# A change to a kernel

A Trainium2 kernel in Tile for eight cores. Each change is traced through the code before it is run; then its result is given, and at the end why.

## The inputs

From the reference program:

~~~python
kernel_name = 'mk_hybrid_d1_jaxref_r4_a5b6dc'
~~~

The reference program's inputs, by name, type and shape, before any split over the cores:

~~~text
L0_attn_a_x: bfloat16 [8, 512, 256]
L0_attn_a_w_qkv: bfloat16 [256, 768]
L0_attn_a_q_scale: bfloat16 [16]
L0_attn_a_k_scale: bfloat16 [16]
L0_attn_a_w_proj: bfloat16 [256, 256]
L0_attn_a_b_proj: bfloat16 [256]
L0_attn_b_W_in: bfloat16 [256, 1024]
L0_attn_b_K_conv: bfloat16 [4, 1, 512]
L0_attn_b_b_conv: bfloat16 [512]
L0_attn_b_W_x: bfloat16 [256, 96]
L0_attn_b_W_dt: bfloat16 [64, 512]
L0_attn_b_b_dt: bfloat16 [512]
L0_attn_b_A_log: bfloat16 [512, 16]
L0_attn_b_D: bfloat16 [512]
L0_attn_b_W_out: bfloat16 [512, 256]
L0_attn_b_b_out: bfloat16 [256]
L0_ffn_W1: bfloat16 [1024, 256]
L0_ffn_b1: bfloat16 [1024]
L0_ffn_W2: bfloat16 [256, 1024]
L0_ffn_b2: bfloat16 [256]
~~~

## The kernel

This version passes the check below. Parts that the changes do not touch are left out, as marked.

~~~python
import numpy as np
import ml_dtypes
from concourse import mybir
import concourse.bass as bass
F = mybir.dt.float32
B = mybir.dt.bfloat16
A = mybir.AluOpType
AF = mybir.ActivationFunctionType
AX = mybir.AxisListType
MB = [0, 126, 252, 378, 445, 512]
TILE_OF = [0, 1, 2, 3, 3]
NCH = 5
T = 512
CL = 44.0
SAFE = 10.0
T_IF = 2.9
P = dict(att=[33.8, 41.7, 51.7, 13.9], soft=[36.7, 4.2, 31.6, 23.1], thr=[1.0, 0, 0, 1.0], pv=5.5, pre=[45.1, 26.3, 35.7, 25.7], head=[24.1, 33.4,
    18.1, 31.6, 29.9], conv=[3, -3, 0.5, 0.5, -0.5], ea=21.2, expo=2.4, core=0.9, ysum=21.5, post=20.0, scan=40.0, tail=[34.2, 30.5, 32.2, 44.1, 21.9],
    tl=[0, 0, 0, 0], hb=[35.9, 26.9, 2.4, 38.7, 3.1], q1=13.2, q2=42.5, wk=27.3, q=27.4, da=28.6, alpha=0, flex=3, onv=[3, 0, 3, 3, 1], ab=[1, 1, 1, 0,
    0], rG=[1, 1, 1, 1, 1], y2=[1, 0, 1, 1], km=1, dx=[1, 1, 1, 0, 0], relu=44.1, dB=10.3)
def input_shard_spec():
    return {"L0_attn_a_x": (("core_a", "core_b", "hbm"), None, None)}
def _rope_tables():
    half = 8
    fr = 1.0 / 2500 ** (np.arange(half, dtype=np.float32) / half)
    ang = np.outer(np.arange(T, dtype=np.float32), fr).astype(np.float32)
    cos = np.cos(np.concatenate([ang, ang], -1))
    sin = np.sin(np.concatenate([ang, ang], -1))
    sin[:, :half] *= -1.0
    tab = np.stack([cos, sin], 1).astype(np.float32)
    return np.ascontiguousarray(tab.reshape(4, 128, 2, 16).transpose(1, 0, 2, 3))
def kernel(tc, ins, outs):
    nc = tc.nc
    out = outs[0]
    V, S, G, PE, SP = nc.vector, nc.scalar, nc.gpsimd, nc.tensor, nc.sync
    def g(n):
        hnd = ins["L0_" + n]
        return hnd[tuple([slice(None)] * len(hnd.shape))]
    rope_d = nc.inline_tensor(_rope_tables(), name="rope_tab")
    id_d = nc.inline_tensor(np.eye(128, dtype=ml_dtypes.bfloat16), name="ident_tab")
    with (
        tc.sbuf_pool(name="const", bufs=1) as cp,
        tc.sbuf_pool(name="work", bufs=2) as wp,
        tc.tile_pool(name="dram", bufs=1, space=bass.MemoryType.DRAM) as dp,
# ... lines 45 to 47 left out
    ):
        stp_cm = tc.sbuf_pool(name="setup", bufs=2)
        stp = stp_cm.__enter__()
        qks = cp.tile([128, 2, 16], B, name="qks")
        qk1 = cp.tile([1, 2, 16], B, name="qk1")
        S.dma_start(out=qk1[0:1, 0, :], in_=g("attn_a_q_scale").unsqueeze(0))
        SP.dma_start(out=qk1[0:1, 1, :], in_=g("attn_a_k_scale").unsqueeze(0))
        S.preload_act_table_set("natural_log_exp_and_others")
        class mp:
            @staticmethod
            def tile(*a, **k):
                return mp.p.tile(*a, **k)
        granted = {}
        class Bank:
            def __init__(self, kind, dt):
                b = granted[kind]
                pool = pX if kind == "X" else pM
                self.t = pool.tile([128, 512 if dt == F else 1024], dt, name=f"{kind.lower()}{b}")
                self.tok = (kind, b)
            def __getitem__(self, k):
                return self.t[k]
        def ps_x(dt=F):
            return Bank("X", dt)
        def ps_m(dt=F):
            return Bank("M", dt)
        U32 = mybir.dt.uint32
        xin = g("attn_a_x")
        x_t = cp.tile([128, 4, 256], B, name="x_t")
        for h2 in range(2):
            SP.dma_start(out=x_t[:, 2 * h2:2 * h2 + 2, :], in_=xin[0, 256 * h2:256 * h2 + 256, :].rearrange("(a p) d -> p a d", p=128))
        ident = cp.tile([128, 128], B, name="ident")
        S.dma_start(out=ident[:], in_=id_d[:, :])
        S.dma_start(out=qks[:, 0, :], in_=g("attn_a_q_scale").unsqueeze(0).to_broadcast([128, 16]))
        S.dma_start(out=qks[:, 1, :], in_=g("attn_a_k_scale").unsqueeze(0).to_broadcast([128, 16]))
        wqkv = stp.tile([128, 2, 768], B, name="wqkv", bufs=1)
        SP.dma_start(out=wqkv[:], in_=g("attn_a_w_qkv").rearrange("(a p) d -> p a d", p=128))
        rope = cp.tile([128, 4, 2, 16], F, name="rope")
        SP.dma_start(out=rope[:], in_=rope_d[:, :, :, :])
        W1r = stp.tile([128, 8, 256], B, name="W1r", bufs=1)
        SP.dma_start(out=W1r[:], in_=g("ffn_W1").rearrange("(a p) d -> p a d", p=128))
        W2r = stp.tile([128, 2, 1024], B, name="W2r", bufs=1)
        SP.dma_start(out=W2r[:], in_=g("ffn_W2").rearrange("(a p) d -> p a d", p=128))
        Alog = cp.tile([128, 4, 16], B, name="Alog")
        SP.dma_start(out=Alog[:], in_=g("attn_b_A_log").rearrange("(a p) n -> p a n", p=128))
        rows = cp.tile([128, 2304], B, name="rows")
        Wp = cp.tile([128, 2, 256], B, name="Wp")
        SP.dma_start(out=Wp[:], in_=g("attn_a_w_proj").rearrange("(a p) d -> p a d", p=128))
        Win = cp.tile([128, 2, 1024], B, name="Win")
        WK = cp.tile([128, 4, 2, 512], B, name="WK")
        Wx = cp.tile([128, 2, 128], B, name="Wx")
        WxB = cp.tile([128, 2, 16], B, name="WxB")
        Wdt = cp.tile([128, 512], B, name="Wdt")
        Dv = cp.tile([128, 4], B, name="Dv")
        Wout = cp.tile([128, 4, 256], B, name="Wout")
        ones = cp.tile([128, 128], B, name="ones")
        V.memset(ones[:], 1.0)
        twos = cp.tile([128, 128], B, name="twos")
        V.memset(twos[:], 2.0)
        nones = cp.tile([128, 128], B, name="nones")
        V.memset(nones[:], -1.0)
        epsl = cp.tile([128, 1], F, name="epsl")
        V.memset(epsl[:], 1e-5)
        epsq = cp.tile([128, 1], F, name="epsq")
        V.memset(epsq[:], 16e-6)
        b1col = cp.tile([128, 1], F, name="b1col")
        V.memset(b1col[:], 0.0)
        V.memset(b1col[64:65, :], 1.0)
        kT = cp.tile([128, 4, T], B, name="kT")
        qTm = [cp.tile([128, 4, 4, 128], B, name=f"qTm{i}") for i in range(2)]
        V.memset(qTm[0][:].bitcast(U32), 0)
        vA = cp.tile([128, 4, 16, 17], B, name="vA")
        qk32 = []
        for i in range(4):
            t = stp.tile([128, 2, 16, 32], B, name=f"qk32_{i}", bufs=1)
# ... lines 122 to 127 left out
        orow = cp.tile([128, 128], B, name="orow")
# ... lines 129 to 148 left out
        tok = {}
        events = {}
# ... lines 151 to 154 left out
        def pcopy(dst, src):
            if pick[0] == "V":
                V.tensor_copy(dst, src)
            else:
                S.copy(dst, src)
        def op(e, dur, acq=(), rel=(), pr=None, lat=0.17):
            return ("op", e, dur, acq, rel, pr, lat)
        def spawn(gen, pr, t=None):
            ch = Ch()
            ch.g, ch.pr, ch.t, ch.req = gen, pr, (cur[0] if t is None else t), None
            chains.append(ch)
            advance(ch)
        cur = [0.0]
        def ev(name):
            events[name] = cur[0]
        def advance(ch):
            save = cur[0]
            cur[0] = ch.t
            while True:
                r = next(ch.g, None)
                if r is None:
                    chains.remove(ch)
                    ch.req = None
                elif r[0] == "P":
                    ch.pr = r[1]
                    continue
                elif r[0] == "T":
                    ch.t += r[1]
                    cur[0] = ch.t
                    continue
                else:
                    ch.req = r
                break
            cur[0] = save
        def pe(cols):
            return cols * 0.00052
        def run():
            while chains:
                moved = True
                while moved:
                    moved = False
                    for ch in list(chains):
                        if ch.req[0] == "wait" and ch.req[1] in events:
                            ch.t = max(ch.t, events[ch.req[1]])
                            advance(ch)
# ... lines 200 to 243 left out
                advance(ch)
        def res(name, n):
            tok[name] = [(0.0, i) for i in range(n)]
        for nm, n in (("X", 4), ("Bs", 2), ("M", 3), ("Y", 1), ("pT", 4), ("ar", 6), ("h", 3), ("cm", 4), ("ffn", 2), ("hd", 1), ("sq", 1), ("rv", 2), ("rg", 2)):
            res(nm, n)
        def ln_chain(x_ap, xn_ap, L):
            st = wp.tile([128, 6], F, name="st", bufs=6)
            mv = wp.tile([128, 2], F, name="mv", bufs=6)
            rs = wp.tile([128, 1], F, name="rs", bufs=6)
            yield op("V", 0.34)
            V.bn_stats(st[0:L, :], x_ap)
            yield op("V", 0.08)
            V.bn_aggr(mv[0:L, :], st[0:L, :])
            yield op("A", 0.19)
            S.activation(rs[0:L, :], mv[0:L, 1:2], AF.Ln, bias=epsl[0:L, :])
            yield op("A", 0.1)
            S.activation(rs[0:L, :], rs[0:L, :], AF.Exp, scale=-0.5)
            yield op("V", 0.3)
            V.tensor_scalar(xn_ap, x_ap, mv[0:L, 0:1], rs[0:L, :], op0=A.subtract, op1=A.mult)
        def tr_chain(xn, L, dst_ap, tpool="M", eng="A"):
            yield op("E", pe(256), acq=[tpool])
            pt = ps_m(B) if tpool == "M" else ps_x(B)
            for kk in range(2):
                PE.transpose(pt[:, kk * 128:kk * 128 + L], xn[0:L, kk * 128:(kk + 1) * 128], ident[0:L, 0:L])
            yield op(eng, 0.27, rel=[pt.tok])
            pcopy(dst_ap, pt[:, 0:256].rearrange("p (a b) -> p a b", a=2)[:, :, 0:L])
        tab = cp.tile([128, 2, 2, 4, 16], B, name="tab")
        def tab_chain():
            yield ("T", 6.2)
            for qk in (1, 0):
                sc = 1.0 if qk == 0 else 4.0
                sw = lambda lo, hi: qks[:, qk, lo:hi].unsqueeze(1).to_broadcast([128, 4, hi - lo])
                yield op("V", 0.36)
                V.scalar_tensor_tensor(tab[:, 0, qk], rope[:, :, 0, :], sc, sw(0, 16), op0=A.mult, op1=A.mult)
                V.scalar_tensor_tensor(tab[:, 1, qk, :, 0:8], rope[:, :, 1, 0:8], sc, sw(8, 16), op0=A.mult, op1=A.mult)
                V.scalar_tensor_tensor(tab[:, 1, qk, :, 8:16], rope[:, :, 1, 8:16], sc, sw(0, 8), op0=A.mult, op1=A.mult)
                ev(f"tab{qk}")
        rqs = {}
        def qkv_chain(tt):
            yield ("T", 2.3 if tt < 2 else 3.0)
            xn = stp.tile([128, 256], B, name="xn0", bufs=4)
            yield from ln_chain(x_t[:, tt, :], xn[:], 128)
            xnT = stp.tile([128, 2, 128], B, name="xnT0", bufs=4)
# ... lines 287 to 291 left out
            def vcopy():
                yield op("A", 0.27, rel=[pv.tok], pr=8)
                S.copy(vA[:, tt, :, 0:16], pv[:, 0:256].rearrange("p (a b) -> p a b", b=16))
                ev(f"v{tt}")
# ... lines 296 to 302 left out
            sq = stp.tile([128, 32, 16], F, name="sq", bufs=1)
            S.activation(sq[:].rearrange("p a b -> p (a b)"), pq[:], AF.Square)
            yield op("V", 0.6, rel=["sq"])
            ss = stp.tile([128, 32], F, name="ss", bufs=4)
# ... lines 307 to 310 left out
            rq = stp.tile([128, 32], B, name="rq", bufs=4)
            S.activation(rq[:], ss[:], AF.Exp, scale=-0.5)
            qc = None
            if tt:
                yield op("A", 0.27, pr=7)
                qc = stp.tile([128, 256], B, name="qc", bufs=3)
# ... lines 317 to 324 left out
        def rope_chain(tt, i, eng, relq):
            E = V if eng == "V" else G
# ... lines 327 to 333 left out
            qn = stp.tile([128, 16, 16], B, name="qn" + sfx)
            t1 = stp.tile([128, 16, 16], B, name="t1" + sfx)
            t2 = stp.tile([128, 16, 16], B, name="t2" + sfx)
# ... lines 337 to 349 left out
            if i:
                yield op("A", 0.48, rel=[pt.tok])
                S.copy(kT[:, :, ts], pv)
                ev(f"k{tt}")
            elif tt == 0:
                yield op("A", 0.96)
                for j in (0, 2):
                    S.copy(qTm[0][32 * j:32 * j + 32, :, j, :], pv[32 * j:32 * j + 32])
                yield op("V", 0.67, rel=[pt.tok])
                for j in (1, 3):
                    V.tensor_copy(qTm[0][32 * j:32 * j + 32, :, j, :], pv[32 * j:32 * j + 32])
            else:
                yield op("V", 0.34, rel=[pt.tok])
                qT = stp.tile([128, 4, 128], B, name="qT")
                V.tensor_copy(qT[:], pv)
                for j in range(4):
                    SP.dma_start(out=qTm[tt % 2][32 * j:32 * j + 32, :, j, :], in_=qT[32 * j:32 * j + 32])
                yield ("T", 3.2)
        def true_max():
            scr = mp.tile([128, 16, 126], B, name="Cb", bufs=3)
# ... lines 370 to 375 left out
            def py(dt=F):
                return pY.tile([128, 512 if dt == F else 1024], dt, name="y")
# ... lines 378 to 421 left out
        smax = cp.tile([128, 4], F, name="smax")
        sflag = cp.tile([128, 1], mybir.dt.int32, name="sflag")
        def flag_chain():
            yield ("T", 1.9)
            yield op("V", 0.5)
            V.tensor_reduce(smax[0:1, 0:2], qk1[0:1], axis=AX.X, op=A.max, apply_absolute_value=True)
            V.tensor_tensor(smax[0:1, 2:3], smax[0:1, 0:1], smax[0:1, 1:2], op=A.mult)
            V.tensor_scalar(sflag[0:1], smax[0:1, 2:3], SAFE, None, op0=A.is_gt)
        guard_at = [T_IF]
        def guard():
            unsafe = nc.values_load(sflag[0:1, 0:1], min_val=0, max_val=1)
            with tc.If(unsafe > 0):
                true_max()
            for e in free:
                free[e] = max(free[e], T_IF + 0.6)
        def q_chain():
            yield ("wait", "q0")
            for tt in range(1, 4):
                if tt >= 2:
                    yield ("wait", f"att{tt - 2}")
                yield from rope_chain(tt, 0, "G", None)
                ev(f"q{tt}")
        W1T = cp.tile([128, 2, 8, 128], B, name="W1T")
        W2T = cp.tile([128, 8, 2, 128], B, name="W2T")
        Aneg = cp.tile([128, 4, 16], F, name="Aneg")
        Abf = cp.tile([128, 4, 16], B, name="Abf")
        dA = cp.tile([128, 4, 16, 128], B, name="dA")
        dD = cp.tile([128, 4, 128], B, name="dD")
        def quant_chain(Wr, w):
            yield ("wait", "k3")
            Wf = Wr[:].rearrange("p a b -> p (a b)")
            wa = stp.tile([128, 2048], B, name="qm", bufs=2)
            yield op("V", 0.7)
            V.tensor_scalar(wa[:], Wf, 0.0, None, op0=A.max)
            yield op("E", 2.2, acq=["M"])
            pt = ps_m()
            for q in range(4):
                PE.matmul(pt[:], twos[:], wa[:, q * 512:(q + 1) * 512], start=q == 0, stop=False)
                PE.matmul(pt[:], nones[:], Wf[:, q * 512:(q + 1) * 512], start=False, stop=q == 3)
            asum = wp.tile([128, 1], F, name=f"asum{w}", bufs=1)
            thr = wp.tile([128, 2], F, name=f"thr{w}", bufs=1)
            yield op("V", 0.6)
            V.tensor_reduce(asum[:], pt[:], axis=AX.X, op=A.add)
            yield op("V", 0.2, rel=[pt.tok])
            V.tensor_scalar(thr[:, 0:1], asum[:], 0.5 / (256 * 1024), 0.5e-5, op0=A.mult, op1=A.add)
            V.tensor_scalar(thr[:, 1:2], asum[:], -0.5 / (256 * 1024), -0.5e-5, op0=A.mult, op1=A.add)
            yield ("wait", "k3" if w == 1 else "quant1")
            m1 = wa
            yield op("V", 0.67)
            V.tensor_scalar(m1[:], Wf, thr[:, 0:1], None, op0=A.is_gt)
            yield op("V", 0.67)
            V.tensor_scalar(Wf, Wf, thr[:, 1:2], None, op0=A.is_lt)
            yield op("V", 1.14)
            V.tensor_tensor(m1[:], m1[:], Wf, op=A.subtract)
            for hf in range(2):
                yield op("E", 0.7, acq=["X"])
                pt = ps_x(B)
                if w == 1:
                    for f in range(8):
                        PE.transpose(pt[:, f * 128:(f + 1) * 128], m1[:, f * 256 + hf * 128: f * 256 + hf * 128 + 128], ident[:])
                    dst = W1T[:, hf].rearrange("p a b -> p (a b)")
                else:
                    for f in range(4):
                        for dd in range(2):
                            PE.transpose(pt[:, (f * 2 + dd) * 128:(f * 2 + dd + 1) * 128], m1[:, dd * 1024 + (hf * 4 + f) * 128: dd * 1024 + (hf * 4 + f) * 128 + 128], ident[:])
                    dst = W2T[:, hf * 4:hf * 4 + 4].rearrange("p a b c -> p (a b c)")
                yield op("V", 0.6, rel=[pt.tok])
                V.tensor_copy(dst, pt[:])
            ev(f"quant{w}")
        def da_chain():
            yield ("T", 9.5)
            yield op("A", 0.15)
            S.activation(Aneg[:].rearrange("p a n -> p (a n)"), Alog[:].rearrange("p a n -> p (a n)"), AF.Exp)
            yield op("V", 0.1)
            V.tensor_scalar(Abf[:].rearrange("p a n -> p (a n)"), Aneg[:].rearrange("p a n -> p (a n)"), -1.0, None, op0=A.mult)
            for dt in range(4):
                yield op("G", 1.95)
                G.affine_select(out=dA[:, dt], in_=Abf[:, dt, :].unsqueeze(2).to_broadcast([128, 16, 128]), compare_op=A.is_equal, fill=0.0, base=0, pattern=[[0, 16], [-1, 128]], channel_multiplier=1)
                ev(f"dA{dt}")
            yield op("G", 0.58)
            G.affine_select(out=dD[:], in_=Dv[:].unsqueeze(2).to_broadcast([128, 4, 128]), compare_op=A.is_equal, fill=0.0, base=0, pattern=[[0, 4], [-1, 128]], channel_multiplier=1)
            ev("dD")
        def wk_chain():
            yield ("wait", "quant2")
            for k in range(4):
                for kk in range(2):
                    yield op("V", 0.34)
                    V.tensor_tensor(WK[:, k, kk, :], Win[:, kk, 0:512], WK[:, k, 1, :], op=A.mult)
            ev("WK")
        xn2T = cp.tile([128, 2, T + 4], B, name="xn2T")
        V.memset(xn2T[:, :, 0:1], 0.0)
        V.memset(xn2T[:, :, T + 1:T + 4], 0.0)
        xm = [cp.tile([128, 256], F, name=f"xm{c}") for c in range(NCH)]
        hlast = cp.tile([128, 4, 16], B, name="hlast")
        V.memset(hlast[:], 0.0)
        def att_chain():
            for c in range(4):
                yield ("wait", f"q{c}")
                if c == 0 and not P["km"]:
                    for tt in range(4):
                        yield ("wait", f"k{tt}")
                yield from (attention(c) if c or not P["km"] else attention0())
        def attention0():
            cell = {}
            def soft(kt, gg, e):
                yield op("A", 0.48, acq=["pT"], rel=[e.tok])
                pTt = wp.tile([128, 512], B, name="pT", bufs=4)
# ... lines 529 to 552 left out
        def attention(c):
            cell = {}
            def soft(h, e):
                yield op("A", 0.48, acq=["pT"], rel=[e.tok])
                pTt = wp.tile([128, 512], B, name="pT", bufs=4)
                S.activation(pTt[:], e[:], AF.Exp)
                if h:
                    yield ("wait", f"pv{c}_{h - 1}")
                else:
                    for tt in range(4):
# ... lines 563 to 570 left out
            for h in range(16):
# ... lines 572 to 579 left out
                if P["thr"][c]:
                    yield ("T", P["thr"][c])
            yield ("wait", f"pv{c}_15")
            ev(f"att{c}")
            spawn(pre_chain(c, cell["o"]), P["pre"][c])
        def pre_chain(c, o):
            ov = o[:, 0:272].rearrange("p (h d) -> p h d", d=17)
            rd = wp.tile([128, 16], F, name="rd")
            yield op("V", 0.17)
            V.reciprocal(rd[:], ov[:, :, 16:17].rearrange("p h o -> p (h o)"))
            on = wp.tile([128, 256], B, name="on")
            yield op("V", 0.34, rel=[o.tok])
            V.tensor_tensor(on[:].rearrange("p (h d) -> p h d", d=16), ov[:, :, 0:16], rd[:].unsqueeze(2).to_broadcast([128, 16, 16]), op=A.mult)
            oT = wp.tile([128, 2, 128], B, name="oT")
            yield from tr_chain(on, 128, oT[:], eng=ce(c))
            yield op("E", pe(768), acq=["M"])
            pp = ps_m()
            for kk in range(2):
                PE.matmul(pp[:, 0:256], oT[:, kk, :], Wp[:, kk, :], start=kk == 0, stop=False)
            PE.matmul(pp[:, 0:256], orow[:], rows[:, 0:256], start=False, stop=True)
            x1 = wp.tile([128, 256], F, name="x1")
            yield op("V", 0.34, rel=[pp.tok])
            V.tensor_tensor(x1[:], pp[:, 0:256], x_t[:, c, :], op=A.add)
            x2 = yield from ffn(x1, 128, F, f"p{c}")
            for m in range(NCH):
                lo, hi = max(MB[m], c * 128), min(MB[m + 1], (c + 1) * 128)
                if lo < hi:
                    SP.dma_start(out=xm[m][lo - MB[m]:hi - MB[m], :], in_=x2[lo - c * 128:hi - c * 128, :])
            xn = wp.tile([128, 256], B, name="xnm")
            yield from ln_chain(x2[:], xn[:], 128)
            yield from tr_chain(xn, 128, xn2T[:, :, 1 + c * 128:1 + (c + 1) * 128], eng=ce(c))
            ev(f"x2_{c}")
        def ce(c):
            return "AV" if c < P["flex"] else "A"
        def ffn(x, L, out_dt, tag):
            fe = ce(int(tag[1])) if tag[0] == "p" else "A"
            xn = wp.tile([128, 256], B, name="xnf")
            yield from ln_chain(x[0:L, :], xn[0:L, :], L)
            xT = wp.tile([128, 2, 128], B, name="xTf")
            yield from tr_chain(xn, L, xT[:, :, 0:L], eng=fe)
            yield ("wait", "quant1")
            yield op("E", pe(12 * L), acq=["M", "ffn"], lat=0.0)
            hT = wp.tile([128, 2, 512], B, name="hT")
            def mm1(hf):
                ph = ps_m()
                for f4 in range(4):
                    f = hf * 4 + f4
                    o = ph[:, f4 * L:(f4 + 1) * L]
                    for kk in range(2):
                        PE.matmul(o, W1T[:, kk, f, :], xT[:, kk, 0:L], start=kk == 0, stop=False)
                    PE.matmul(o, rows[:, 768 + f * 128:768 + (f + 1) * 128], orow[:, 0:L], start=False, stop=True)
                return ph
            def relu(hf, ph):
                yield op(fe, 0.05 + 4 * L * 0.00084, rel=[ph.tok])
                if pick[0] == "V":
                    V.tensor_scalar(hT[:, hf, 0:4 * L], ph[:, 0:4 * L], 0.0, None, op0=A.max)
                else:
                    S.activation(hT[:, hf, 0:4 * L], ph[:, 0:4 * L], AF.Relu)
                ev(f"rl{tag}_{hf}")
            for hf in range(2):
                if hf:
                    yield op("E", pe(12 * L), acq=["M"], lat=0.0)
                ph = mm1(hf)
                cur[0] += 0.2
                spawn(relu(hf, ph), P["relu"])
                cur[0] -= 0.2
            yield ("wait", "quant2")
            yield ("wait", f"rl{tag}_0")
            yield op("E", pe(1024), acq=["M"], lat=0.0)
            po = ps_m()
            for f in range(4):
                PE.matmul(po[0:L, 0:256], hT[:, 0, f * L:(f + 1) * L], W2T[:, f].rearrange("p a b -> p (a b)"), start=f == 0, stop=False)
            yield ("wait", f"rl{tag}_1")
            yield op("E", pe(1280))
            for f in range(4):
                PE.matmul(po[0:L, 0:256], hT[:, 1, f * L:(f + 1) * L], W2T[:, 4 + f].rearrange("p a b -> p (a b)"), start=False, stop=False)
            PE.matmul(po[0:L, 0:256], orow[:, 0:L], rows[:, 256:512], start=False, stop=True)
            xo = wp.tile([128, 256], out_dt, name="xo" + ("b" if out_dt == B else "f"))
            yield op("V", 0.34, rel=[po.tok, "ffn"])
            V.tensor_tensor(xo[0:L, :], po[0:L, 0:256], x[0:L, :], op=A.add)
            return xo
        cs_d = [dp.tile([16, 128], B, name=f"csd{c}") for c in range(NCH)]
        st = [dict() for _ in range(NCH)]
        def head_chain():
            yield ("wait", "WK")
            for m in range(NCH):
                yield ("wait", f"x2_{TILE_OF[m]}")
                if m >= 3:
                    yield ("wait", f"y2_{m - 3}")
                yield from head(m)
        def head(c):
            t0, t1 = MB[c], MB[c + 1]
            L = t1 - t0
            W = 4 * L
# ... lines 674 to 679 left out
            def conv_chain():
# ... lines 681 to 690 left out
                if not P["dx"][c]:
                    cx = mp.tile([128, W], B, name="cx", bufs=1)
# ... lines 693 to 697 left out
                ec = mp.tile([128, W], F, name="ec", bufs=1)
# ... lines 699 to 702 left out
                sc = mp.tile([128, W], B, name="sc", bufs=1)
                yield op("A", aw + 0.1)
                S.activation(sc[:], ec[:], AF.Exp, scale=-1.0)
                u = mp.tile([128, W], B, name="u", bufs=3)
                yield op("V", 0.6 if P["dx"][c] else 0.3, rel=[pc.tok] if P["dx"][c] else [])
                V.tensor_tensor(u[:], sc[:], cxa, op=A.mult)
                d["u"] = u
                ev(f"u{c}")
            def db_chain(Bt):
                dB = mp.tile([128, 16, L], B, name="dB", bufs=3)
                yield op("G", 1.92 * L / 126, pr=5)
                G.affine_select(out=dB[0:L], in_=Bt[0:L, :].unsqueeze(2).to_broadcast([L, 16, L]), compare_op=A.is_equal, fill=0.0, base=0, pattern=[[0, 16], [-1, L]], channel_multiplier=1)
                d["dB"] = dB
                ev(f"dB{c}")
# ... lines 717 to 723 left out
            dr = mp.tile([128, 128], B, name="dr")
            yield op("A", 0.25)
            S.activation(dr[:, 0:L], px[:, 0:L], AF.Identity, bias=b1col[:])
            Bt = mp.tile([128, 16], B, name="Bt")
# ... lines 728 to 730 left out
            Cb = mp.tile([128, 16, L], B, name="Cb", bufs=3)
# ... lines 732 to 742 left out
            tz = mp.tile([128, W], F, name="tz", bufs=1)
            if P["ab"][c]:
# ... lines 745 to 750 left out
                de = mp.tile([128, W], B, name="de", bufs=3)
                yield op("V", 0.06 + W * 0.00105, rel=[pz.tok])
                V.scalar_tensor_tensor(de[:], pz[:, 0:W], 0.0, tz[:], op0=A.max, op1=A.add)
            else:
# ... lines 755 to 760 left out
                de = mp.tile([128, W], B, name="de", bufs=3)
# ... lines 762 to 764 left out
            ev(f"de{c}")
            spawn(ea_chain(c), P["ea"])
            yield ("wait", f"u{c}")
            du = mp.tile([128, W], B, name="du", bufs=1)
            yield op("V", 0.34)
            V.tensor_tensor(du[:], de[:], d["u"][:], op=A.mult)
            yield op("E", pe(512), acq=["M"])
            pd = ps_m(B)
            for dt in range(4):
                PE.transpose(pd[0:L, dt * 128:(dt + 1) * 128], du[:, dt * L:(dt + 1) * L], ident[:])
            duT = mp.tile([128, 512], B, name="duT", bufs=3)
# ... lines 776 to 780 left out
        def headb_chain(c):
            t0, t1 = MB[c], MB[c + 1]
            L = t1 - t0
            W = 4 * L
            aw = W * 0.00084
            if c:
                yield ("wait", f"hb{c - 1}")
            if c >= 2:
                yield ("wait", f"y2_{c - 2}")
# ... lines 790 to 795 left out
            cr = mp.tile([128, W], B, name="cr", bufs=1)
            yield op(ce(c), aw + 0.05, rel=[pr.tok])
            pcopy(cr[:], pr[:, 0:W])
            er = mp.tile([128, W], F, name="er", bufs=1)
# ... lines 800 to 803 left out
            sr = mp.tile([128, W], B, name="sr", bufs=1)
            yield op("A", aw + 0.1)
            S.activation(sr[:], er[:], AF.Exp, scale=-1.0)
            r = mp.tile([128, W], B, name="r", bufs=2)
            yield op("G", 0.12 + W * 0.00195) if P["rG"][c] else op("V", 0.06 + W * 0.00054)
            (G if P["rG"][c] else V).tensor_tensor(r[:], sr[:], cr[:], op=A.mult)
            st[c]["r"] = r
            ev(f"hb{c}")
        NA = 6
        acnt = [0]
        aring = [cp.tile([128, 508], F, name=f"aring{i}") for i in range(NA)]
        apitch = [0] * NA
        for k in range(NA):
            G.memset(aring[k][:].rearrange("p (n t) -> p n t", t=127)[:, :, 0:1], 0.0)
            apitch[k] = 127
        def ea_chain(c):
            d = st[c]
            L, W, de = d["L"], d["W"], d["de"]
            P1 = L + 1
            if c:
                yield ("wait", f"eadone{c - 1}")
            for i in range(16):
                dt, n4 = divmod(i, 4)
                yield ("wait", f"dA{dt}")
                yield op("E", pe(4 * L), acq=["X", "ar"], lat=0.0)
                ea = ps_x()
                for n in range(4):
                    PE.matmul(ea[:, n * L:(n + 1) * L], dA[:, dt, n4 * 4 + n, :], de[:, dt * L:(dt + 1) * L], start=True, stop=True)
                k = acnt[0] % NA
                acnt[0] += 1
                def expo(i=i, k=k, ea=ea):
                    a = aring[k][:, 0:4 * P1].rearrange("p (n t) -> p n t", t=P1)
                    if apitch[k] != P1:
                        yield op("G", 0.06, pr=4)
                        G.memset(a[:, :, 0:1], 0.0)
                        apitch[k] = P1
                    yield op("A", 0.05 + W * 0.00084, rel=[ea.tok])
                    S.activation(a[:, :, 1:P1], ea[:, 0:W].rearrange("p (n t) -> p n t", t=L), AF.Exp)
                    d[("a", i)] = aring[k]
                    ev(f"a{c}_{i}")
                cur[0] += 0.2
                spawn(expo(), P["expo"] + i * 0.01)
                cur[0] -= 0.2
            ev(f"eadone{c}")
        def core_chain():
            for c in range(NCH):
                yield ("wait", f"hd{c}")
                yield ("wait", f"dB{c}")
                yield from core(c)
        def core(c):
# ... lines 854 to 857 left out
            def post(i, h):
                dt, n4 = divmod(i, 4)
                ns = slice(n4 * 4, n4 * 4 + 4)
                if c + 1 < NCH:
                    yield op("G", 0.13, lat=0.0, pr=6)
                    G.tensor_copy(hlast[:, dt, ns], h[:, :, L:P1].rearrange("p n o -> p (n o)"))
                yield ("wait", f"Cb{c}")
                nv = P["onv"][c]
                onv = (i * nv) // 16 != ((i + 1) * nv) // 16 or (c == NCH - 1 and i >= 13)
                yield op("V" if onv else "G", 0.34 * f if onv else 1.1 * f, acq=["cm"], rel=["h"], pr=P["post"])
                cm = mp.tile([128, 4, L], B, name="cm", bufs=4)
                (V if onv else G).tensor_tensor(cm[:], h[:, :, 1:P1], Cb[:, ns, :], op=A.mult)
                d[("cm", i)] = cm
                ev(f"cm{c}_{i}")
            def ysum():
                for i in range(16):
                    dt, n4 = divmod(i, 4)
                    yield ("wait", f"cm{c}_{i}")
                    if dt == 0 and n4 == 0:
                        yield ("wait", "dD")
                    yield op("E", pe(4 * L) + (pe(L) if n4 == 3 else 0), acq=["Y"] if i == 0 else [], rel=["cm"])
                    if i == 0:
                        d["py"] = pY.tile([128, 512], F, name="y")
# ... lines 881 to 890 left out
            def scan(i, pb):
                dt, n4 = divmod(i, 4)
                yield ("wait", f"a{c}_{i}")
                if i:
                    yield ("wait", f"sc{c}_{i - 1}")
                yield op("V", 0.05 + 4 * P1 * 0.00209, acq=["h"], rel=[pb.tok, "Bs", "ar"])
                h = mp.tile([128, 4, P1], B, name="h", bufs=3)
                V.tensor_tensor_scan(h[:].rearrange("p n t -> p (n t)"), d[("a", i)][:, 0:4 * P1], pb[:, 0:4 * P1], 0.0, op0=A.mult, op1=A.add)
                events[f"sc{c}_{i}"] = free["V"]
                spawn(post(i, h), P["post"])
            for i in range(16):
                dt, n4 = divmod(i, 4)
# ... lines 903 to 911 left out
        def tail(c):
            d = st[c]
            L, W, py = (d[k] for k in ("L", "W", "py"))
            t0, t1 = MB[c], MB[c + 1]
            yield ("wait", f"hb{c}")
            last = c == NCH - 1
            y2 = mp.tile([128, W], B, name="y2l" if last else "y2", bufs=1)
            if not last and P["y2"][c]:
                yield op("A", 0.05 + W * 0.00084, rel=["Y"], pr=3)
                S.copy(y2[:], py[:, 0:W])
                yield op("G", 0.12 + W * 0.00195)
                G.tensor_tensor(y2[:], y2[:], d["r"][:], op=A.mult)
                ev(f"y2_{c}")
            elif not last:
                yield op("V", 0.06 + W * 0.00105, rel=["Y"], pr=3)
                V.tensor_tensor(y2[:], py[:, 0:W], d["r"][:], op=A.mult)
                ev(f"y2_{c}")
            for dt in range(4):
                sl = slice(dt * L, (dt + 1) * L)
                if last:
                    yield ("wait", f"ys{c}_{dt}")
                    yield op("V", 0.06 + L * 0.00105, rel=["Y"] if dt == 3 else [])
                    V.tensor_tensor(y2[:, sl], py[:, sl], d["r"][:, sl], op=A.mult)
                yield op("E", pe(256 if dt else 512), acq=["M"] if dt == 0 else [], lat=0.17 if dt == 3 else 0.0)
                if dt == 0:
                    po = ps_m()
                    PE.matmul(po[0:L, 0:256], orow[:, 0:L], rows[:, 512:768], start=True, stop=False)
                PE.matmul(po[0:L, 0:256], y2[:, sl], Wout[:, dt, :], start=False, stop=dt == 3)
            if last:
                ev(f"y2_{c}")
                spawn(filler(cur[0] + 7.0), 99)
            x3 = wp.tile([128, 256], F, name="x3")
            yield op("V", 0.34, rel=[po.tok])
            V.tensor_tensor(x3[0:L, :], po[0:L, 0:256], xm[c][0:L, :], op=A.add)
            x4 = yield from ffn(x3, L, B, f"t{c}")
            every = mp.tile([128, 8, 256], B, name="every", bufs=1)
            yield op("G", 0.2)
            with tc.collective(replica_groups=[list(range(8))], shared_outs=[every[0:L]], sems=1) as cc:
                (recv,) = cc.sems
                cc.remote_dma_broadcast_einops(every[0:L], x4[0:L], remote_sem=recv, repeat="R p f -> S p R f")
                cc.wait_inc(recv, 16, acquire=[every[0:L]])
            SP.dma_start(out=out[:, t0:t1, :].rearrange("r p d -> p r d"), in_=every[0:L])
        def filler(until):
            w = None
            while cur[0] < until:
                yield op("E", 0.11, lat=0.0)
                if w is None:
                    w = pY.tile([128, 512], F, name="y")
                PE.matmul(w[:, 0:128], ones[:], ones[:], start=True, stop=True)
        ET = mybir.EngineType
        with tc.sbuf_pool(name="mamba", bufs=2, reuse_waits="tile") as mp_:
            mp.p = mp_
            with tc.manual_schedule(engines={ET.PE, ET.Activation, ET.DVE, ET.Pool, ET.SP}):
# ... lines 965 to 968 left out
                for tt in range(4):
                    spawn(qkv_chain(tt), tt, 0.0)
                spawn(quant_chain(W1r, 1), P["q1"], 0.0)
                spawn(quant_chain(W2r, 2), P["q2"], 0.0)
                spawn(da_chain(), P["da"], 0.0)
                spawn(wk_chain(), P["wk"], 0.0)
                spawn(q_chain(), P["q"], 0.0)
                spawn(att_chain(), 70, 0.0)
                spawn(head_chain(), 30, 0.0)
                spawn(core_chain(), 40, 0.0)
                run()
        stp_cm.__exit__(None, None, None)
~~~

## The check

Each version is built for the chip and then run in the instruction-level simulator with its race detector on. The run must end, and the outputs must be finite and agree with the reference within bounds. A version can fail by a data race, a semaphore race, a deadlock, NaN or inf, wrong values, a read of memory that it has not written, or a refusal by the build. The simulator fills memory that was never written with NaN and refuses most reads of bytes that still belong to an earlier tile. Tile gives a tile its slot at its first write; tiles of one tag take their slots in the order in which the code first writes them, while other ready work may be reordered; a deadlock over slots is found when the kernel is built.

## Change 1, to the kernel above

~~~diff
--- before.py
+++ after.py
@@ -7,17 +7,20 @@
 A = mybir.AluOpType
 AF = mybir.ActivationFunctionType
 AX = mybir.AxisListType
-MB = [0, 126, 252, 378, 445, 512]
+SPLITS = [[0, 126, 252, 378, 445, 512], [0, 62, 188, 314, 440, 512], [0, 94, 220, 346, 440, 512],
+          [0, 126, 252, 378, 462, 512], [0, 110, 236, 362, 440, 512]]
 TILE_OF = [0, 1, 2, 3, 3]
 NCH = 5
+NA = 7
 T = 512
 CL = 44.0
 SAFE = 10.0
 T_IF = 2.9
-P = dict(att=[33.8, 41.7, 51.7, 13.9], soft=[36.7, 4.2, 31.6, 23.1], thr=[1.0, 0, 0, 1.0], pv=5.5, pre=[45.1, 26.3, 35.7, 25.7], head=[24.1, 33.4,
-    18.1, 31.6, 29.9], conv=[3, -3, 0.5, 0.5, -0.5], ea=21.2, expo=2.4, core=0.9, ysum=21.5, post=20.0, scan=40.0, tail=[34.2, 30.5, 32.2, 44.1, 21.9],
-    tl=[0, 0, 0, 0], hb=[35.9, 26.9, 2.4, 38.7, 3.1], q1=13.2, q2=42.5, wk=27.3, q=27.4, da=28.6, alpha=0, flex=3, onv=[3, 0, 3, 3, 1], ab=[1, 1, 1, 0,
-    0], rG=[1, 1, 1, 1, 1], y2=[1, 0, 1, 1], km=1, dx=[1, 1, 1, 0, 0], relu=44.1, dB=10.3)
+P = dict(att=[44.1, 34.5, 0.5, 10.1], soft=[5.7, 13.1, 2.0, 34.1], thr=[1.8, 0, 1.3, 1.0], pv=12.9, pre=[6.3, 16.9, -14.9, 11.6], head=[13.3, 9.4,
+    33.3, 13.5, 12.0], conv=[6, 0.5, 3, 3, 0.5], ea=18.5, expo=22.0, core=9.0, ysum=19.6, post=-0.8, scan=52.0, tail=[48.0, 20.6, 54.9, 37.2, 18.1],
+    tl=[0, 0, 0, 0], hb=[32.9, 28.2, 8.9, 5.7, 8.2], q1=11.8, q2=22.2, wk=8.3, q=15.1, da=24.7, alpha=0.002, flex=3, onv=[3, 0, 1, 0, 1], ab=[1, 1, 1, 1,
+    1], rG=[1, 1, 0, 0, 0], y2=[0, 1, 1, 1], km=1, dx=[0, 0, 0, 1, 0], relu=43.6, dB=4.3, mb=3, ln1=[0, 0, 0, 0], ln2=[0, 0, 0, 0], ln3=[0, 0, 0, 1, 0],
+    uG=[0, 0, 0, 0, 0], duG=[1, 1, 0, 0, 0], qG=[0, 0], wkG=1, wkq=1, x1p=[0, 0, 0, 0])
 def input_shard_spec():
     return {"L0_attn_a_x": (("core_a", "core_b", "hbm"), None, None)}
 def _rope_tables():
@@ -31,6 +34,7 @@
     return np.ascontiguousarray(tab.reshape(4, 128, 2, 16).transpose(1, 0, 2, 3))
 def kernel(tc, ins, outs):
     nc = tc.nc
+    MB = SPLITS[P["mb"]]
     out = outs[0]
     V, S, G, PE, SP = nc.vector, nc.scalar, nc.gpsimd, nc.tensor, nc.sync
     def g(n):
@@ -244,9 +248,9 @@
                 advance(ch)
         def res(name, n):
             tok[name] = [(0.0, i) for i in range(n)]
-        for nm, n in (("X", 4), ("Bs", 2), ("M", 3), ("Y", 1), ("pT", 4), ("ar", 6), ("h", 3), ("cm", 4), ("ffn", 2), ("hd", 1), ("sq", 1), ("rv", 2), ("rg", 2)):
+        for nm, n in (("X", 4), ("Bs", 2), ("M", 3), ("Y", 1), ("pT", 4), ("ar", NA), ("h", 4), ("cm", 5), ("ffn", 2), ("y2", 1), ("tl", 2), ("hd", 1), ("sq", 1), ("rv", 2), ("rg", 2)):
             res(nm, n)
-        def ln_chain(x_ap, xn_ap, L):
+        def ln_chain(x_ap, xn_ap, L, onA=0):
             st = wp.tile([128, 6], F, name="st", bufs=6)
             mv = wp.tile([128, 2], F, name="mv", bufs=6)
             rs = wp.tile([128, 1], F, name="rs", bufs=6)
@@ -258,8 +262,15 @@
             S.activation(rs[0:L, :], mv[0:L, 1:2], AF.Ln, bias=epsl[0:L, :])
             yield op("A", 0.1)
             S.activation(rs[0:L, :], rs[0:L, :], AF.Exp, scale=-0.5)
-            yield op("V", 0.3)
-            V.tensor_scalar(xn_ap, x_ap, mv[0:L, 0:1], rs[0:L, :], op0=A.subtract, op1=A.mult)
+            if onA:
+                yield op("V", 0.08)
+                nb = wp.tile([128, 1], F, name="nb", bufs=6)
+                V.scalar_tensor_tensor(nb[0:L, :], mv[0:L, 0:1], -1.0, rs[0:L, :], op0=A.mult, op1=A.mult)
+                yield op("A", 0.5)
+                S.activation(xn_ap, x_ap, AF.Identity, bias=nb[0:L, :], scale=rs[0:L, :])
+            else:
+                yield op("V", 0.3)
+                V.tensor_scalar(xn_ap, x_ap, mv[0:L, 0:1], rs[0:L, :], op0=A.subtract, op1=A.mult)
         def tr_chain(xn, L, dst_ap, tpool="M", eng="A"):
             yield op("E", pe(256), acq=[tpool])
             pt = ps_m(B) if tpool == "M" else ps_x(B)
@@ -352,12 +363,16 @@
                 S.copy(kT[:, :, ts], pv)
                 ev(f"k{tt}")
             elif tt == 0:
-                yield op("A", 0.96)
-                for j in (0, 2):
-                    S.copy(qTm[0][32 * j:32 * j + 32, :, j, :], pv[32 * j:32 * j + 32])
-                yield op("V", 0.67, rel=[pt.tok])
-                for j in (1, 3):
+                def half():
+                    yield op("A", 0.48)
+                    S.copy(qTm[0][0:32, :, 0, :], pv[0:32])
+                    ev("q0a")
+                spawn(half(), -1)
+                yield op("V", 1.0)
+                for j in (1, 2, 3):
                     V.tensor_copy(qTm[0][32 * j:32 * j + 32, :, j, :], pv[32 * j:32 * j + 32])
+                yield ("wait", "q0a")
+                yield op("V", 0.0, rel=[pt.tok])
             else:
                 yield op("V", 0.34, rel=[pt.tok])
                 qT = stp.tile([128, 4, 128], B, name="qT")
@@ -471,8 +486,8 @@
             V.tensor_scalar(m1[:], Wf, thr[:, 0:1], None, op0=A.is_gt)
             yield op("V", 0.67)
             V.tensor_scalar(Wf, Wf, thr[:, 1:2], None, op0=A.is_lt)
-            yield op("V", 1.14)
-            V.tensor_tensor(m1[:], m1[:], Wf, op=A.subtract)
+            yield op("G", 4.1) if P["qG"][w - 1] else op("V", 1.14)
+            (G if P["qG"][w - 1] else V).tensor_tensor(m1[:], m1[:], Wf, op=A.subtract)
             for hf in range(2):
                 yield op("E", 0.7, acq=["X"])
                 pt = ps_x(B)
@@ -501,13 +516,13 @@
             yield op("G", 0.58)
             G.affine_select(out=dD[:], in_=Dv[:].unsqueeze(2).to_broadcast([128, 4, 128]), compare_op=A.is_equal, fill=0.0, base=0, pattern=[[0, 4], [-1, 128]], channel_multiplier=1)
             ev("dD")
-        def wk_chain():
-            yield ("wait", "quant2")
-            for k in range(4):
-                for kk in range(2):
-                    yield op("V", 0.34)
-                    V.tensor_tensor(WK[:, k, kk, :], Win[:, kk, 0:512], WK[:, k, 1, :], op=A.mult)
-            ev("WK")
+        def wk_chain(k):
+            yield ("wait", "quant2" if P["wkq"] else "k3")
+            wg = k < P["wkG"]
+            for kk in range(2):
+                yield op("G", 1.12) if wg else op("V", 0.34)
+                (G if wg else V).tensor_tensor(WK[:, k, kk, :], Win[:, kk, 0:512], WK[:, k, 1, :], op=A.mult)
+            ev(f"WK{k}")
         xn2T = cp.tile([128, 2, T + 4], B, name="xn2T")
         V.memset(xn2T[:, :, 0:1], 0.0)
         V.memset(xn2T[:, :, T + 1:T + 4], 0.0)
@@ -596,25 +611,31 @@
             pp = ps_m()
             for kk in range(2):
                 PE.matmul(pp[:, 0:256], oT[:, kk, :], Wp[:, kk, :], start=kk == 0, stop=False)
-            PE.matmul(pp[:, 0:256], orow[:], rows[:, 0:256], start=False, stop=True)
+            xp = P["x1p"][c]
+            PE.matmul(pp[:, 0:256], orow[:], rows[:, 0:256], start=False, stop=not xp)
             x1 = wp.tile([128, 256], F, name="x1")
-            yield op("V", 0.34, rel=[pp.tok])
-            V.tensor_tensor(x1[:], pp[:, 0:256], x_t[:, c, :], op=A.add)
+            if xp:
+                PE.matmul(pp[:, 0:256], ident[:], x_t[:, c, :], start=False, stop=True)
+                yield op("A", 0.3, rel=[pp.tok])
+                S.copy(x1[:], pp[:, 0:256])
+            else:
+                yield op("V", 0.34, rel=[pp.tok])
+                V.tensor_tensor(x1[:], pp[:, 0:256], x_t[:, c, :], op=A.add)
             x2 = yield from ffn(x1, 128, F, f"p{c}")
             for m in range(NCH):
                 lo, hi = max(MB[m], c * 128), min(MB[m + 1], (c + 1) * 128)
                 if lo < hi:
                     SP.dma_start(out=xm[m][lo - MB[m]:hi - MB[m], :], in_=x2[lo - c * 128:hi - c * 128, :])
             xn = wp.tile([128, 256], B, name="xnm")
-            yield from ln_chain(x2[:], xn[:], 128)
+            yield from ln_chain(x2[:], xn[:], 128, P["ln2"][c])
             yield from tr_chain(xn, 128, xn2T[:, :, 1 + c * 128:1 + (c + 1) * 128], eng=ce(c))
             ev(f"x2_{c}")
         def ce(c):
             return "AV" if c < P["flex"] else "A"
         def ffn(x, L, out_dt, tag):
-            fe = ce(int(tag[1])) if tag[0] == "p" else "A"
+            fe = ce(int(tag[1])) if tag[0] == "p" else "AV" if int(tag[1]) == NCH - 1 else "A"
             xn = wp.tile([128, 256], B, name="xnf")
-            yield from ln_chain(x[0:L, :], xn[0:L, :], L)
+            yield from ln_chain(x[0:L, :], xn[0:L, :], L, P["ln1" if tag[0] == "p" else "ln3"][int(tag[1])])
             xT = wp.tile([128, 2, 128], B, name="xTf")
             yield from tr_chain(xn, L, xT[:, :, 0:L], eng=fe)
             yield ("wait", "quant1")
@@ -661,7 +682,8 @@
         cs_d = [dp.tile([16, 128], B, name=f"csd{c}") for c in range(NCH)]
         st = [dict() for _ in range(NCH)]
         def head_chain():
-            yield ("wait", "WK")
+            for k in range(4):
+                yield ("wait", f"WK{k}")
             for m in range(NCH):
                 yield ("wait", f"x2_{TILE_OF[m]}")
                 if m >= 3:
@@ -704,8 +726,9 @@
                 yield op("A", aw + 0.1)
                 S.activation(sc[:], ec[:], AF.Exp, scale=-1.0)
                 u = mp.tile([128, W], B, name="u", bufs=3)
-                yield op("V", 0.6 if P["dx"][c] else 0.3, rel=[pc.tok] if P["dx"][c] else [])
-                V.tensor_tensor(u[:], sc[:], cxa, op=A.mult)
+                ug = P["uG"][c] and not P["dx"][c]
+                yield op("G", 0.12 + W * 0.00195) if ug else op("V", 0.06 + W * (0.00105 if P["dx"][c] else 0.00054), rel=[pc.tok] if P["dx"][c] else [])
+                (G if ug else V).tensor_tensor(u[:], sc[:], cxa, op=A.mult)
                 d["u"] = u
                 ev(f"u{c}")
             def db_chain(Bt):
@@ -766,8 +789,8 @@
             spawn(ea_chain(c), P["ea"])
             yield ("wait", f"u{c}")
             du = mp.tile([128, W], B, name="du", bufs=1)
-            yield op("V", 0.34)
-            V.tensor_tensor(du[:], de[:], d["u"][:], op=A.mult)
+            yield op("G", 0.12 + W * 0.00195) if P["duG"][c] else op("V", 0.06 + W * 0.00054)
+            (G if P["duG"][c] else V).tensor_tensor(du[:], de[:], d["u"][:], op=A.mult)
             yield op("E", pe(512), acq=["M"])
             pd = ps_m(B)
             for dt in range(4):
@@ -809,7 +832,6 @@
             (G if P["rG"][c] else V).tensor_tensor(r[:], sr[:], cr[:], op=A.mult)
             st[c]["r"] = r
             ev(f"hb{c}")
-        NA = 6
         acnt = [0]
         aring = [cp.tile([128, 508], F, name=f"aring{i}") for i in range(NA)]
         apitch = [0] * NA
@@ -862,10 +884,13 @@
                     yield op("G", 0.13, lat=0.0, pr=6)
                     G.tensor_copy(hlast[:, dt, ns], h[:, :, L:P1].rearrange("p n o -> p (n o)"))
                 yield ("wait", f"Cb{c}")
+                if c or i:
+                    yield ("wait", f"ca{c * 16 + i - 1}")
                 nv = P["onv"][c]
                 onv = (i * nv) // 16 != ((i + 1) * nv) // 16 or (c == NCH - 1 and i >= 13)
                 yield op("V" if onv else "G", 0.34 * f if onv else 1.1 * f, acq=["cm"], rel=["h"], pr=P["post"])
-                cm = mp.tile([128, 4, L], B, name="cm", bufs=4)
+                events[f"ca{c * 16 + i}"] = 0.0
+                cm = mp.tile([128, 4, L], B, name="cm", bufs=5)
                 (V if onv else G).tensor_tensor(cm[:], h[:, :, 1:P1], Cb[:, ns, :], op=A.mult)
                 d[("cm", i)] = cm
                 ev(f"cm{c}_{i}")
@@ -894,7 +919,7 @@
                 if i:
                     yield ("wait", f"sc{c}_{i - 1}")
                 yield op("V", 0.05 + 4 * P1 * 0.00209, acq=["h"], rel=[pb.tok, "Bs", "ar"])
-                h = mp.tile([128, 4, P1], B, name="h", bufs=3)
+                h = mp.tile([128, 4, P1], B, name="h", bufs=4)
                 V.tensor_tensor_scan(h[:].rearrange("p n t -> p (n t)"), d[("a", i)][:, 0:4 * P1], pb[:, 0:4 * P1], 0.0, op0=A.mult, op1=A.add)
                 events[f"sc{c}_{i}"] = free["V"]
                 spawn(post(i, h), P["post"])
@@ -917,13 +942,13 @@
             last = c == NCH - 1
             y2 = mp.tile([128, W], B, name="y2l" if last else "y2", bufs=1)
             if not last and P["y2"][c]:
-                yield op("A", 0.05 + W * 0.00084, rel=["Y"], pr=3)
+                yield op("A", 0.05 + W * 0.00084, acq=["y2", "tl"], rel=["Y"], pr=3)
                 S.copy(y2[:], py[:, 0:W])
                 yield op("G", 0.12 + W * 0.00195)
                 G.tensor_tensor(y2[:], y2[:], d["r"][:], op=A.mult)
                 ev(f"y2_{c}")
             elif not last:
-                yield op("V", 0.06 + W * 0.00105, rel=["Y"], pr=3)
+                yield op("V", 0.06 + W * 0.00105, acq=["y2", "tl"], rel=["Y"], pr=3)
                 V.tensor_tensor(y2[:], py[:, 0:W], d["r"][:], op=A.mult)
                 ev(f"y2_{c}")
             for dt in range(4):
@@ -932,7 +957,7 @@
                     yield ("wait", f"ys{c}_{dt}")
                     yield op("V", 0.06 + L * 0.00105, rel=["Y"] if dt == 3 else [])
                     V.tensor_tensor(y2[:, sl], py[:, sl], d["r"][:, sl], op=A.mult)
-                yield op("E", pe(256 if dt else 512), acq=["M"] if dt == 0 else [], lat=0.17 if dt == 3 else 0.0)
+                yield op("E", pe(256 if dt else 512), acq=["M"] if dt == 0 else [], lat=0.17 if dt == 3 else 0.0, rel=["y2"] if dt == 3 and not last else [])
                 if dt == 0:
                     po = ps_m()
                     PE.matmul(po[0:L, 0:256], orow[:, 0:L], rows[:, 512:768], start=True, stop=False)
@@ -944,8 +969,8 @@
             yield op("V", 0.34, rel=[po.tok])
             V.tensor_tensor(x3[0:L, :], po[0:L, 0:256], xm[c][0:L, :], op=A.add)
             x4 = yield from ffn(x3, L, B, f"t{c}")
-            every = mp.tile([128, 8, 256], B, name="every", bufs=1)
-            yield op("G", 0.2)
+            every = W2r[:].rearrange("p a (b d) -> p (a b) d", d=256) if c % 2 else W1r[:]
+            yield op("G", 0.2, rel=[] if last else ["tl"])
             with tc.collective(replica_groups=[list(range(8))], shared_outs=[every[0:L]], sems=1) as cc:
                 (recv,) = cc.sems
                 cc.remote_dma_broadcast_einops(every[0:L], x4[0:L], remote_sem=recv, repeat="R p f -> S p R f")
@@ -971,7 +996,8 @@
                 spawn(quant_chain(W1r, 1), P["q1"], 0.0)
                 spawn(quant_chain(W2r, 2), P["q2"], 0.0)
                 spawn(da_chain(), P["da"], 0.0)
-                spawn(wk_chain(), P["wk"], 0.0)
+                for k in range(4):
+                    spawn(wk_chain(k), P["wk"], 0.0)
                 spawn(q_chain(), P["q"], 0.0)
                 spawn(att_chain(), 70, 0.0)
                 spawn(head_chain(), 30, 0.0)
~~~

### Trace

1. The diff in order.
 - `MB` becomes `SPLITS[3]` = [0,126,252,378,462,512]; `NA` moves to module level as 7; `P` gets new priorities and switches.
 - Tokens: `ar` 7, `h` 4, `cm` 5, new `y2` 1 and `tl` 2.
 - `ln_chain` gains an ACT form using tag `nb`.
 - q tile 0 is split between a spawned `half` and VectorE.
 - The quant subtraction, `u` and `du` can move to GpSimd.
 - `wk_chain` is split into four chains with events `WK0..3`.
 - `x1p` branch; `fe` for the last tail; `aring` has 7 tiles.
 - `post` is ordered through `ca` events; `cm` bufs 5, `h` bufs 4.
 - The tail takes `y2` and `tl`; `every` becomes a view of `W1r` or `W2r`.

2. Chunks. L is 126, 126, 126, 84, 50, and the first four boundaries are unchanged. Chunk 3 takes tile 2 rows 378..384 into `xm[3]` rows 0:6 and tile 3 rows 384..462 into 6:84. Chunk 4 is 462..512, rows 0:50. `TILE_OF` makes chunks 3 and 4 wait for `x2_3`, after both pieces. No row is left unwritten.

3. Is every `P` key still present? All old keys survive, and `mb`, `ln1..3`, `uG`, `duG`, `qG`, `wkG`, `wkq`, `x1p` are defined with enough entries. `ln1` and `ln2` have 4 entries and are indexed by c<4; `ln3` has 5.

4. `ln_chain` on ACT is active only for tail 3. `nb` = (mean·-1)·rs, then Identity(rs·x + nb), which equals (x-mean)·rs. Both `nb[0:L]` and `rs[0:L]` are [84,1] and written just before. The Trainium skill's ScalarE page gives `func(scale * in + bias)` with per-partition pointer operands; Identity is already used in `dr`. Correct values.

5. q tile 0. `half` copies j=0 on ACT; VectorE copies j=1,2,3 at partitions 32, 64, 96. All four blocks are written. Could the bank be handed on before ACT reads it? `yield ("wait", "q0a")` precedes the op with `rel=[pt.tok]`, and `q0a` is set after the copy is emitted. The two engines share a bank in different quadrants, and Tile orders same-bank pairs.

6. `wk_chain(k)`: kk=0 reads slice `[k,1]` and writes `[k,0]`; kk=1 multiplies `[k,1]` in place. The four k are disjoint. k=0 runs on GpSimd with SBUF bf16 operands. `head_chain` waits for all of `WK0..WK3`, so the former `WK` wait is replaced in full on the printed lines.

7. `x1p` is all 0, so `stop=not xp` is True and the old path remains. `qG` and `uG` are 0. `duG` is 1 for c=0,1: `de`, `u` and `du` are SBUF tiles, legal for GpSimd.

8. `dx` = [0,0,0,1,0], so `cx` (bufs=1) is now used by chunks 0, 1, 2, 4. Could chunk 1 write `cx` before chunk 0's `u` read is emitted? `head(c)` waits for `u{c}` before `du`, and `head_chain` runs heads in sequence, so `conv_chain` c+1 starts after that read. The middle of `conv_chain` is left out; the release of `pc` there cannot be seen. `ab` is now all 1; part of that branch is left out, but its visible shapes scale with W.

9. `aring`: uses 0..6 take slots 0..6, use 7 returns to slot 0, use 79 is slot 2. Use 7 acquires `ar` only after one release, and scans are chained by `sc{c}_{i-1}`, so the first release is scan 0, the reader of slot 0. Pitch: 127 for chunks 0–2, then 85, then 51. Each slot's first use at a new pitch runs the `apitch` memset before Exp writes columns 1:P1. All 4·P1 columns read by the scan are written.

10. `post` order. c=0,i=0 skips the wait and sets `ca0`; i=1 waits `ca0`; c=1,i=0 waits `ca15`; the last is c=4,i=15 waiting `ca78`. Names line up. Could this close a cycle? Post n waits only on earlier posts, on `Cb{c}` and on a `cm` token; `ysum` consumes `cm` in the same order. `h` tokens now return in scan order, four against `bufs=4`, and five `cm` against 5. The ordering is tighter than before.

11. Tail tokens. `y2` is taken with `tl` and given back at dt=3, after the last matmul reading the one-slot tile is requested. The last tail uses `y2l` and takes neither. Tail 2 needs a `tl`, returned by the collective of tail 0 or 1, which depends on `M`, `ffn` and quant events, none of which waits for tail 2. No cycle. Can three tails overlap `x3` (bufs 2)? Tail 4 takes no `tl`, and tails 2 and 3 may both be open. Tail 4 would then need its `x3` before tail 2's final add, although a whole chunk of scans lies between. `tail[2]` = 54.9 looks low priority, but the picking lines of `run` are left out; the printed text does not establish that order.

12. `every`. `W1r[:]` is [128,8,256]; `W2r` viewed as (a b)=2·4=8, d=256 is contiguous, [128,8,256]. Both are bf16, as is `x4`. Could a peer overwrite weights still being quantised? The tail's `ffn` waits for `quant1` and `quant2`, set after the last reads of `Wf`, so those reads precede the collective in trace order. `shared_outs=[every[0:L]]` names the bytes, letting Tile tie the collective to earlier accessors, including chunk 0's output DMA before chunk 2 reuses `W1r`. Collective and `SP.dma_start` are emitted with no yield between. `stp` exits after `run()`, so its space is not given to `mamba`.

13. Space: `h` +1024, `cm` +1024, `aring` about +2048, `nb` +192, `cx` about +480, against `every` -4096 and `y2l` about -128: about +544 bytes. The total cannot be formed.

14. Remaining: the last tail's `fe` "AV" uses `pick` in `relu` and `pcopy`, as `ce` already does. `y2` = [0,1,1,1] puts an SBUF-only product on GpSimd after ACT evacuates `py`; legal.

15. Weighing: no certain fault emerges. The riskiest access is the remote write into `W1r`/`W2r`, closed by the waits on `quant1` and `quant2` and by `shared_outs`. The residual risk is a slot deadlock on `x3` from the new priorities. The forecast is a pass.

Verdict before the run: it passes the check (chance of passing: 73 in 100).

### Result

The version passed the check.

## Why change 1 passed

A near version deadlocked:

~~~text
concourse.bass_interp.DeadlockException: Deadlock detected!
Tile y2_3911 (needed by I-3917, InstTensorCopy from kernel.py::946) is waiting for a slot of tag 'y2' (without tag= or offset=, a tile's tag is its name) of pool 'mamba' (bufs=1); all of that tag's slots are held by y2_3610.
Tile y_3938 (needed by I-3939, InstMatmult from kernel.py::909) is waiting for a slot of tag 'y' (without tag= or offset=, a tile's tag is its name) of pool 'psY' (bufs=1); all of that tag's slots are held by y_3637.
[cut]
~~~

From that version to this one (the hunks that bear on the fault; one other is left out):

~~~diff
--- before.py
+++ after.py
@@ -249,5 +249,5 @@
         def res(name, n):
             tok[name] = [(0.0, i) for i in range(n)]
-        for nm, n in (("X", 4), ("Bs", 2), ("M", 3), ("Y", 1), ("pT", 4), ("ar", NA), ("h", 4), ("cm", 5), ("ffn", 2), ("hd", 1), ("sq", 1), ("rv", 2), ("rg", 2)):
+        for nm, n in (("X", 4), ("Bs", 2), ("M", 3), ("Y", 1), ("pT", 4), ("ar", NA), ("h", 4), ("cm", 5), ("ffn", 2), ("y2", 1), ("tl", 2), ("hd", 1), ("sq", 1), ("rv", 2), ("rg", 2)):
             res(nm, n)
         def ln_chain(x_ap, xn_ap, L, onA=0):
@@ -943,5 +943,5 @@
             y2 = mp.tile([128, W], B, name="y2l" if last else "y2", bufs=1)
             if not last and P["y2"][c]:
-                yield op("A", 0.05 + W * 0.00084, rel=["Y"], pr=3)
+                yield op("A", 0.05 + W * 0.00084, acq=["y2", "tl"], rel=["Y"], pr=3)
                 S.copy(y2[:], py[:, 0:W])
                 yield op("G", 0.12 + W * 0.00195)
@@ -949,5 +949,5 @@
                 ev(f"y2_{c}")
             elif not last:
-                yield op("V", 0.06 + W * 0.00105, rel=["Y"], pr=3)
+                yield op("V", 0.06 + W * 0.00105, acq=["y2", "tl"], rel=["Y"], pr=3)
                 V.tensor_tensor(y2[:], py[:, 0:W], d["r"][:], op=A.mult)
                 ev(f"y2_{c}")
@@ -958,5 +958,5 @@
                     yield op("V", 0.06 + L * 0.00105, rel=["Y"] if dt == 3 else [])
                     V.tensor_tensor(y2[:, sl], py[:, sl], d["r"][:, sl], op=A.mult)
-                yield op("E", pe(256 if dt else 512), acq=["M"] if dt == 0 else [], lat=0.17 if dt == 3 else 0.0)
+                yield op("E", pe(256 if dt else 512), acq=["M"] if dt == 0 else [], lat=0.17 if dt == 3 else 0.0, rel=["y2"] if dt == 3 and not last else [])
                 if dt == 0:
                     po = ps_m()
@@ -971,5 +971,5 @@
             x4 = yield from ffn(x3, L, B, f"t{c}")
             every = W2r[:].rearrange("p a (b d) -> p (a b) d", d=256) if c % 2 else W1r[:]
-            yield op("G", 0.2)
+            yield op("G", 0.2, rel=[] if last else ["tl"])
             with tc.collective(replica_groups=[list(range(8))], shared_outs=[every[0:L]], sems=1) as cc:
                 (recv,) = cc.sems
~~~

The weakest place was the single slot of tag `y2` in pool `mamba` (`bufs=1`). A tail writes it before its four projection matmuls, and the last of those, at dt=3, is its final reader. If a later chunk's y2 write is placed in the manual order before that matmul, the new tile needs a slot that the old one still holds.

The near version's message shows this: y2_3911, needed by I-3917 (a copy), waits while y2_3610 holds the slot, and y_3938 waits for the `y` slot held by y_3637. There the write had only `rel=["Y"]`, so the list scheduler was free to place it early. Likely the older tile's remaining matmuls stood behind I-3939 on the PE queue; the cut message does not name that pair.

In this version the write has `acq=["y2", "tl"]` and `y2` (one token) returns with `rel=["y2"] if dt == 3 and not last else []`, so the next tail's write is issued only after the last reader. `tl` (two tokens) also bounds the non-last tails between that write and the op before the collective. One further hunk between the near version and this one is not printed, so no run with the tokens alone is shown. The deciding rule, with `bufs=1` one slot per tag until its holder is released, comes from the message.

On a chip. No chip run of this version is shown, and a pass in the simulator leaves that open.

The trace in hindsight. Step 11 decided it: `y2` comes back at dt=3, after the last matmul reading the one-slot tile. It did not say what happens without the token, which the near version shows.

Recounted: in step 9, use 79 mod 7 is 2 and the pitches 127, 85 and 51 are right, and step 13's 1024+1024+2048+192+480-4096-128 is 544.

Steps 5, 6 and 8 rest partly on left-out lines, as does step 11 for `run`. The pass settles the doubt about `x3` slots for this order only.

To carry over. When a hand-written list scheduler issues work into a one-slot tag, check that a token, an event wait or the order of the chains keeps the next tile's first write behind the last reader of the tile that holds the slot, here the dt=3 matmul.
